# A change to a kernel

A Trainium2 kernel in raw Bass. Each change is traced through the code before it is run; then its result is given, and at the end why.

## The inputs

The reference program's inputs, by name, type and shape:

~~~text
x: float32 [6250, 256]
src: int32 [100000]
dst: int32 [100000]
edge_weight: float32 [100000]
L0_mix_W_qk: float32 [2, 256, 256]
L0_mix_b_qk: float32 [2, 256]
L0_mix_W_v: float32 [256, 256]
L0_mix_b_v: float32 [256]
L0_mix_gamma: float32 [256]
L0_mix_beta: float32 [256]
L0_ffn_gamma: float32 [256]
L0_ffn_beta: float32 [256]
L0_ffn_Wr: float32 [256, 8]
L0_ffn_br: float32 [8]
L0_ffn_W1: float32 [8, 256, 512]
L0_ffn_b1: float32 [8, 512]
L0_ffn_W2: float32 [8, 512, 256]
L0_ffn_b2: float32 [8, 256]
~~~

## The kernel

This version passes the check below. Parts that the changes do not touch are left out, as marked.

~~~python
from contextlib import ExitStack
import concourse.bass as bass
from concourse import mybir
F32 = mybir.dt.float32
BF16 = mybir.dt.bfloat16
I32 = mybir.dt.int32
U32 = mybir.dt.uint32
ALU = mybir.AluOpType
ACT = mybir.ActivationFunctionType
AX_X = mybir.AxisListType.X
P = 128
PI = 3.141592653589793
MAGIC = 12582912.0
TURN_HI = 6.28125
TURN_MID = 0.0019350051879882812
TURN_LO = 2.0 * PI - TURN_HI - TURN_MID
def gnn_layer(nc, x, src, dst, edge_weight, W_qk, b_qk, W_v, b_v, bn_gamma, bn_beta,
              gamma, beta, Wr, br, W1, b1, W2, b2, out):
    N, D = x.shape
    NE = src.shape[0]
    NX, _, H = W1.shape
    KB = D // P
    NT = (N + P - 1) // P
    FULL = N // P
    TAIL = N - FULL * P
# ... lines 26 to 31 stand in the diff
    CAP = P - 1
    G = 4
    NOROW = 512.0
    LEVELS = 6
    NEWT = 2 * LEVELS
# ... lines 37 to 50 left out
    assert EP * EL == NE and EL % BL == 0 and TAIL and D == 2 * P and H % P == 0 and MT <= P and 4 <= EARLY < LEAST and 3 * (EARLY - 1) >= NT - 1
    ctx = ExitStack()
    with ctx:
# ... lines 54 to 59 left out
        incl_d = dram("incl_d", [NB, BL])
        incl_out = incl_d.rearrange("(p c) l -> p (c l)", p=EP)
        ends_d = dram("ends_d", [EP, NB // EP])
        rec_d = dram("rec_d", [NE, REC])
        send_d = dram("send_d", [2 * HALF, DM])
        first_d = dram("first_d", [N, D])
        R1 = sb("R1", [P, NT * DM])
# ... lines 67 to 91 left out
        i_f, j_f, g_i, g_j, cnt, incl, theta, turn = [prep(EL, parts=EP) for _ in range(8)]
        i_raw, j_raw = incl.bitcast(I32), cnt.bitcast(I32)
        rec = prep(EL, REC, parts=EP)
# ... lines 95 to 102 left out
        rows = chunk(G, BL)
# ... lines 104 to 118 left out
        LmI = chunk(G, P)
        Yt = chunk(G, P)
# ... lines 121 to 133 left out
        bvB = soft(D)
        addrow = Pacc.rearrange("p k d -> p (k d)")[:, 0:DC]
        addhi = Pacc.rearrange("p k d -> p (k d)")[:, DC:DC + DC // 2].bitcast(BF16)
        turned0 = soft(KB, D)
        late = Carve(R4)
# ... lines 139 to 144 stand in the diff
        xm = [moe(DM) for _ in range(2)]
        xmT = [moe(D) for _ in range(2)]
        hT = [moe(H // P, P) for _ in range(2)]
        yb = [moe(D) for _ in range(2)]
        rebuilt = [moe(D) for _ in range(2)]
# ... lines 150 to 200 left out
        poff = sb("poff", [P, 1])
# ... lines 202 to 242 left out
        o1 = [bank[h][:, 0:2 * P].rearrange("p (c n) -> p c n", c=2) for h in range(2)]
        o2 = [bank[2 + h][:, 0:2 * P].rearrange("p (c n) -> p c n", c=2) for h in range(2)]
        gb = [bank[5 + h].rearrange("p (c n) -> p c n", c=2) for h in range(2)]
        TB, apV, misc = bank[4], bank[5], bank[7]
        apM = [bank[6][:, 0:D], bank[5][:, D:2 * D]]
# ... lines 248 to 254 stand in the diff
                  "w_loaded bias_loaded ends_ready pads0 pads1 zeros_out entry_ready entry_psum tiles_ready top_sent next_sent gates_ok xt0 xt1 xm0 xm1 dest_ready back_own "
                  "xmT_psum xmT_done w1_own b1_loaded h_psum hT_done y_psum y_done ysc0 ysc1 "
                  "first0 first1 mixed u_done v_own t_done wexp_need wexp_done x_own r_own t_own "
                  "scan_ok angles_ok xstats_ok pn_ok pT_ok lamstats_ok bn_ok hits_own M_ready comb_moved addrow_ok addparts_ok parts_made dve_settled pool_settled idx_set empty_group swap_ready swapped").split():
            S[n] = sem("s_" + n)
# ... lines 260 to 264 left out
            def link(ins):
                n[0] += 1
                ins.then_inc(s, 1)
                eng.wait_ge(s, n[0])
            link.n = n
            return link
        def at_least(eng, s, v):
            if not isinstance(v, int) or v > 0:
# ... lines 273 to 278 stand in the diff
        a_tgt, a_oth, a_cs, a_co, a_lim, a_single = [ahead_fld[:, i, :] for i in range(6)]
        posA, posB = pos[:, 0, :], pos[:, 1, :]
        c_t, c_o, c_cs, c_co, c_last = [cur[:, i, :] for i in range(5)]
        PERF = 7
        def spread_into(k):
            return misc if isinstance(k, int) else TB
        def reach(lv):
            return 2 << lv
# ... lines 287 to 298 left out
        def _(sp):
# ... lines 300 to 302 left out
            for half, part in enumerate("ab"):
                sp.dma_start(x_all[:, 4 * half:4 * half + 4, :], xg_src[:, 4 * half:4 * half + 4, :]).then_inc(S["xld0" + part], 16)
# ... lines 305 to 310 left out
            for dstt, s in ((wq, W_qk[0]), (wv, W_v)):
                sp.dma_start(dstt, s.rearrange("(k p) e -> p k e", p=P)).then_inc(S["wload"], 16)
            sp.dma_start(wr_s[:, :, :], Wr.rearrange("(k p) e -> p k e", p=P)).then_inc(S["wload"], 16)
            for dstt, s in ((bq_c, b_qk[0]), (bng_c, bn_gamma), (bnb_c, bn_beta), (gam_c, gamma), (bet_c, beta)):
                with nc.allow_non_contiguous_dma(reason="one column of a small vector"):
                    sp.dma_start(dstt[:, :], s.rearrange("(k p) -> p k", p=P)).then_inc(S["wload"], 16)
            for dstt, s, n in ((bvB, b_v, D), (brB, br, NX)):
                sp.dma_start(dstt[:, :], bcast_row(s, n)).then_inc(S["wload"], 16)
            with nc.allow_non_contiguous_dma(reason="one column of a small vector"):
# ... lines 320 to 334 stand in the diff
            for e in range(NX):
                if e:
                    sp.wait_ge(S["w_loaded"], 32 * e)
                sp.dma_start(w1s[:, e], W1[e].rearrange("(k p) h -> p k h", p=P)).then_inc(S["w_loaded"], 16)
                sp.dma_start(w2s[:, e], W2[e].rearrange("(k p) d -> p k d", p=P)).then_inc(S["w_loaded"], 16)
# ... lines 340 to 383 left out
        def _(pool):
            link = chain(pool, S["pool"])
            TSp, TTp = nc.gpsimd.tensor_scalar, nc.gpsimd.tensor_tensor
# ... lines 387 to 422 left out
                                    allow_small_or_imprecise_dtypes=True))
            link(nc.gpsimd.tensor_scalar(sought[:, :], sought[:, :], 0.5, None, ALU.add))
            link(nc.gpsimd.tensor_scalar(minsub[:, :], prow[:, :], float(P - 1), None, ALU.is_ge))
            link(nc.gpsimd.tensor_scalar(maxsub[:, :], prow[:, :], 1.0, None, ALU.is_ge))
# ... lines 427 to 432 stand in the diff
            link(TSp(g_i, i_f, float(D), None, ALU.is_ge))
            link(TSp(g_j, j_f, float(D), None, ALU.is_ge))
            link(TTp(incl, g_i, g_j, ALU.add))
            TSp(cnt, incl, -1.0, 2.0, ALU.mult, ALU.add).then_inc(S["cnt_ready"], 1)
            link(TSp(rec[:, :, 0], i_f, float(D - 1), None, ALU.min))
            link(TSp(rec[:, :, 2], j_f, float(D - 1), None, ALU.min))
            link(nc.gpsimd.tensor_copy(rec[:, :, 6], g_i))
            link(TTp(rec[:, :, 1], rec[:, :, 2], rec[:, :, 0], ALU.subtract))
            link(TTp(g_j, i_f, j_f, ALU.subtract))
            link(TSp(rec[:, :, 7], g_j, 0.0, None, ALU.is_equal))
# ... lines 443 to 454 stand in the diff
            link(TSp(turn, theta, 0.0, None, ALU.max))
            link(TSp(part_turn, theta, 0.0, None, ALU.min))
            link(TTp(turn, turn, part_turn, ALU.subtract))
            link(TSp(turn, turn, -1.0, PI / 2, ALU.mult, ALU.add))
# ... lines 459 to 463 left out
            def gather_blocks(k):
                pool.wait_ge(S["blk_seen"], k + 1)
                settle(pool)
                nc.gpsimd.tensor_copy(sought_in[:, :], sought[:, :])
                found_by(k, 1, TSp(found[:, 0, :], seen[:, 0, :], 0.5, NB / 2.0, ALU.mult, ALU.add))
                found_by(k, 2, TSp(found[:, 1, :], found[:, 0, :], float(NB - 1), None, ALU.min))
                nc.gpsimd.tensor_copy(idx[:, 0, :], found[:, 1, :]).then_inc(S["idx_set"], 1)
                pool.wait_ge(S["idx_set"], k * 2 + 1)
                settle(pool)
                TSp(sought[:, :], sought[:, :], float(CAP * G), None, ALU.add).then_inc(S["sought_next"], 1)
                for g in range(G):
                    nc.gpsimd.indirect_dma_start(
                        out=rows[:, g, :], out_offset=None, in_=incl_d,
                        in_offset=bass.IndirectOffsetOnAxis(ap=idx[:, 0, g:g + 1], axis=0)).then_inc(S["rows_in"], 16)
            def gather_steps(k):
                pool.wait_ge(S["pos_seen"], k + 1)
                at_least(pool, S["flds_own"], k * PERF)
                settle(pool)
                TSp(found[:, 0, :], found[:, 1, :], float(BL), BL / 2.0, ALU.mult, ALU.add)
                found_by(k, 3, TSp(found[:, 2, :], seen[:, 1, :], 0.5, None, ALU.mult))
                found_by(k, 4, nc.gpsimd.tensor_tensor(found[:, 2, :], found[:, 2, :], found[:, 0, :], ALU.add))
                TSp(idx[:, 1, :], found[:, 2, :], float(NE - 1), None, ALU.min).then_inc(S["idx_set"], 1)
                pool.wait_ge(S["idx_set"], k * 2 + 2)
                settle(pool)
                for g in range(G):
                    nc.gpsimd.indirect_dma_start(
                        out=recs[:, g, :], out_offset=None, in_=rec_d,
                        in_offset=bass.IndirectOffsetOnAxis(ap=idx[:, 1, g:g + 1], axis=0)).then_inc(S["recs_in"], 16)
            def fields(k):
                def level(i, last):
                    last.then_inc(S["flds_own"], 1)
                    pool.wait_ge(S["flds_own"], k * PERF + i)
                    settle(pool)
                r_i, r_d, r_j, r_c, r_s, r_n, r_g, r_e = [recs[:, :, i] for i in range(REC)]
                pool.wait_ge(S["recs_in"], k * (16 * G) + 16 * G)
                at_least(pool, S["taken"], k)
                at_least(pool, S["TB_psum"], k)
                settle(pool)
                level(1, TTp(sub, slotnum[:, :], r_n, ALU.subtract))
                TSp(v1, sub, minsub[:, :], None, ALU.is_ge)
                TSp(v2, sub, maxsub[:, :], None, ALU.is_le)
                TSp(v3, slotnum[:, :], total[:, :], None, ALU.is_lt)
                TSp(a_lim, sub, -1.0, prow[:, :], ALU.mult, ALU.add)
                level(2, TTp(isj, sub, r_g, ALU.add))
                TTp(v1, v1, v2, ALU.mult)
                TSp(sg, isj, 2.0, -1.0, ALU.mult, ALU.add)
                TTp(twin, isj, r_e, ALU.mult)
                level(3, TTp(dj, isj, r_d, ALU.mult))
                TTp(v1, v1, v3, ALU.mult)
                TTp(a_oth, r_j, dj, ALU.subtract)
                TTp(sg, r_s, sg, ALU.mult)
                TTp(twin, twin, r_e, ALU.subtract)
                level(4, TTp(a_tgt, dj, r_i, ALU.add))
                TSp(a_single, twin, 1.0, None, ALU.add)
                TTp(a_cs, r_c, v1, ALU.mult)
                TTp(a_co, sg, v1, ALU.mult)
                level(5, TSp(a_tgt, a_tgt, -NOROW, None, ALU.add))
                level(6, TTp(a_tgt, a_tgt, v1, ALU.mult))
                TSp(slotnum[:, :], slotnum[:, :], float(CAP * G), None, ALU.add)
# ... lines 523 to 535 stand in the diff
            nc.gpsimd.memset(keep[:, :, :], 1.0)
            nc.gpsimd.tensor_copy(col0b, col0[:, :])
            nc.gpsimd.tensor_scalar(ident2, ident[:, :], 2.0, None, ALU.mult)
# ... lines 539 to 547 stand in the diff
                fields(k + 2)
                gather_steps(k + 3)
                gather_blocks(k + 4)
            pool.wait_ge(S["recs_in"], n * (16 * G) + 3 * 16 * G)
            settle(pool)
# ... lines 553 to 556 left out
            for i in range(3):
                part = addparts[32 * i:32 * i + 1, :]
                pl(nc.gpsimd.tensor_copy(addhi, addrow))
                pl(nc.gpsimd.tensor_copy(part, addhi[32 * i:32 * i + 1, :]))
                if i < 2:
                    pl(TTp(addrow, addrow, addhi, ALU.subtract))
# ... lines 563 to 573 left out
            def send_back(i, b, into):
                pool.wait_ge(S["y_done"], i + 3)
                settle(pool)
                nc.gpsimd.indirect_dma_start(
                    out=into, out_offset=bass.IndirectOffsetOnAxis(ap=dest_now[b][:, :], axis=0),
                    in_=yb[b], in_offset=None, bounds_check=N - 1, oob_is_err=False).then_inc(S[f"ysc{b}"], 16)
            def fetch_first(i, b, n):
                pool.wait_ge(S["dest_ready"], i + 1)
                at_least(pool, S["mixed"], n)
# ... lines 583 to 614 left out
                send_back(last * 2 + b, b, out)
            pairs = pool.value_load(pairs_i[0:1, 1:2], min_val=2 * LEAST, max_val=MT // 2)
            for b in range(2):
                pool.wait_ge(S[f"ysc{b}"], pairs * 16)
                settle(pool)
# ... lines 620 to 628 stand in the diff
                t0, t1 = BATCH[i]
                nc.scalar.activation(stdv[:, t0:t1], mv[:, t0:t1, 1], ACT.Sqrt, bias=eps).then_inc(S["act"], 1)
            def norm_rows(q, b, W=GRP):
                nt, r = (W + P - 1) // P, W % P or P
                at_least(act, S["mix_psum"], q - 2)
# ... lines 634 to 638 left out
            def search(k, gs):
                at_least(act, S["sought_next"], k)
                for g in gs:
                    last = nc.scalar.activation(junk[:, g, :], ends, ACT.Sign, bias=sought[:, g:g + 1], scale=-1.0,
                                                accum_out=seen[:, 0, g:g + 1])
                if gs[-1] == G - 1:
                    last.then_inc(S["blk_seen"], 1)
            def search_in(k, gs):
                act.wait_ge(S["rows_in"], k * (16 * G) + 16 * G)
                for g in gs:
                    last = nc.scalar.activation(rows[:, g, :], rows[:, g, :], ACT.Sign, bias=sought_in[:, g:g + 1], scale=-1.0,
                                                accum_out=seen[:, 1, g:g + 1])
                if gs[-1] == G - 1:
                    last.then_inc(S["pos_seen"], 1)
            def turned_in(q, W=GRP):
                act.wait_ge(S["xT_psum"], q + 1)
                for kb in range(KB):
                    last = nc.scalar.activation(xnT[:, kb, bass.ds(q * GRP, W)], bank[kb][:, 0:W], ACT.Copy)
                last.then_inc(S["xT_done"], 1)
            def exps(q, W=GRP):
                act.wait_ge(S["ebias_ready"], q + 1)
                at_least(act, S["exT_psum"], q)
# ... lines 661 to 665 left out
            def mix_step(q, b):
                norm_rows(q + 2, (b + 2) % 3, TAIL if isinstance(q, int) and q + 2 == NG12 else GRP)
                turned_in(q + 2, TAIL if isinstance(q, int) and q + 2 == NG12 else GRP)
# ... lines 669 to 677 left out
            mix_step(0, 0)
            exps(1)
            mix_step(1, 1)
# ... lines 681 to 683 left out
            mix_step(2, 2)
            exps(3)
            mix_step(3, 0)
# ... lines 687 to 689 left out
            search(0, range(G))
            act.wait_ge(S["rstd_ready"], 4)
            for q in range(4, NG12 - 1):
                mix_step(q, q % 3)
                exps(q + 1)
                if q == 4:
                    act.wait_ge(S["angles_ok"], 1)
# ... lines 697 to 712 stand in the diff
                act.wait_ge(S["V_psum"], k * G + (g + 1))
                nc.scalar.activation(Vs[:, :], apV[:, 0:D], ACT.Copy).then_inc(S["V_done"], 1)
            def moved_GT(k):
                for h in range(2):
                    act.wait_ge(S["GT_psum"], k * 2 + (h + 1))
                    nc.scalar.activation(GT[:, 2 * h:2 * h + 2, :], gb[h], ACT.Copy).then_inc(S["GT_done"], 1)
            def better(k, lv):
                into = Yt if lv < LEVELS - 1 else Jt
                d = reach(lv)
                if lv == LEVELS - 1:
                    act.wait_ge(S["Jt_own"], k + 1)
# ... lines 724 to 729 stand in the diff
            def scaled(k, which, gs):
                act.wait_ge(S["Ot_ready" if which else "Rt_ready"], k + 1)
                if which == 0:
                    act.wait_ge(S["GT_psum"], k * 2 + 2)
                else:
                    act.wait_ge(S["B_ready"], k + 1)
                into, ones_, by = ((Bmat, Rt, c_cs), (Both, Ot, c_co))[which]
                for g in gs:
                    last = nc.scalar.activation(into[:, g, :], ones_[:, g, :], ACT.Copy, scale=by[:, g:g + 1])
                last.then_inc(S["scaled_rows"], 1)
            def last_writes(k):
                act.wait_ge(S["Rt_ready"], k + 1)
                act.wait_ge(S["M_psum"], k * (2 * G) + 2 * G)
                for g in range(G):
                    last = nc.scalar.activation(STm[:, g, :], Rt[:, g, :], ACT.Copy, scale=c_last[:, g:g + 1])
                last.then_inc(S["ST_ready"], 1)
            act.sem_inc(S["Y_done"], 2)
            act.wait_ge(S["empty_group"], 1)
# ... lines 748 to 753 stand in the diff
                search(k + 4, (2, 3))
                scaled(k, 0, (0, 1))
                better(k, 1)
                search_in(k + 3, (0, 1))
                apply_v(k, 1)
                scaled(k, 0, (2, 3))
                better(k, 2)
                search_in(k + 3, (2, 3))
# ... lines 762 to 778 left out
            nc.scalar.activation(comb[:, :, 0:D], bank[0].rearrange("p (a b) -> p a b", a=KB), ACT.Copy).then_inc(S["comb_moved"], 1)
            def norms(q, nt=4, r=P):
# ... lines 781 to 783 left out
                for t in range(at, at + nt):
                    last = nc.scalar.activation(squares[0:r, t - at, :], row_all[0:r, t, 0:D], ACT.Square, bias=row_all[0:r, t, MEAN:MEAN + 1], scale=-1.0,
# ... lines 786 to 812 left out
            def moe_gelu(i, b):
                e = act.value_load(ttab[0:1, 0, bass.ds(i, 1)], min_val=0, max_val=NX - 1)
                at_least(act, S["y_psum"], i)
# ... lines 816 to 838 left out
        def _(dve):
# ... lines 840 to 856 left out
            def scales(i):
                dve.wait_ge(S["act"], i + 1)
                t0, t1 = BATCH[i]
                own(nc.vector.reciprocal(rstd[:, t0:t1], stdv[:, t0:t1]))
                STT(nmr[:, t0:t1], mv[:, t0:t1, 0], -1.0, rstd[:, t0:t1], ALU.mult, ALU.mult).then_inc(S["rstd_ready"], 1)
            row_stats("xld0a", 0, 4).then_inc(S["xstats_ok"], 1)
            scales(0)
            row_stats("xld0b", 4, 8)
            row_stats("xld1", 8, 16).then_inc(S["xstats_ok"], 1)
            scales(1)
# ... lines 867 to 871 left out
            def maxima(q, W=GRP):
# ... lines 873 to 878 left out
                at_least(dve, S["exp_done"], q)
                TT(new_m[:, :], run_m[:, :], grp_m[:, :], ALU.max).then_inc(S["dve"], 1)
                dve.wait_ge(S["dve"], n0 + 2)
                TT(dm[:, :], run_m[:, :], new_m[:, :], ALU.subtract)
                TT(ebias[:, :], bk_c[:, :], new_m[:, :], ALU.subtract).then_inc(S["dve"], 1)
                dve.wait_ge(S["dve"], n0 + 3)
                nc.vector.tensor_copy(run_m[:, :], new_m[:, :])
                TT(ebias[:, :], ebias[:, :], bk_c[:, :], ALU.subtract).then_inc(S["ebias_ready"], 1)
# ... lines 887 to 898 left out
            def weighted_sum(q):
                dve.wait_ge(S["mix_psum"], q + 1)
# ... lines 901 to 903 left out
                last.then_inc(S["mix_acc"], 1)
            def mix_step(q, b):
                const = isinstance(q, int)
                if not const or q > 0:
                    weighted_sum(q - 1)
                turned_exps(q, TAIL if const and q == NG12 else GRP)
                if not const or q + 1 <= NG12:
                    maxima(q + 1, TAIL if const and q + 1 == NG12 else GRP)
            dve.wait_ge(S["keys_loaded"], 32)
            maxima(0)
# ... lines 914 to 929 stand in the diff
            scales(3)
            def mix_steps(lo, hi):
                with loop(dve, lo, hi) as k:
                    for b in range(3):
                        mix_step(k * 3 + (b + 1), (b + 1) % 3)
# ... lines 935 to 947 left out
            def take_fields(k):
                dve.wait_ge(S["flds_ready"], k + 1)
                nc.vector.tensor_copy(fld[:, 0:6, :].rearrange("p a g -> p (a g)"), ahead_fld.rearrange("p a g -> p (a g)"))\
                    .then_inc(S["taken"], 1)
                dve.wait_ge(S["taken"], k + 1)
# ... lines 953 to 971 left out
                STT(cob, posB, 0.0, co, ALU.is_equal, ALU.mult)
                dve.wait_ge(S["marks_ready"], k + 1)
            def other_part(k):
                for g in range(G):
# ... lines 976 to 981 stand in the diff
            def find_last(k):
                dve.wait_ge(S["D_psum"], k + 1)
                STT(lastw, misc[:, G * KB:G * KB + G], 0.0, single, ALU.is_equal, ALU.mult).then_inc(S["swap_ready"], 1)
# ... lines 985 to 990 stand in the diff
                dve.wait_ge(S["swap_ready"], k + 1)
                dve.wait_ge(S["ST_ready"], k + 1)
                for dst_, s_ in ((c_t, tgt), (c_o, oth), (c_cs, csb), (c_co, cob), (c_last, lastw)):
                    nc.vector.tensor_copy(dst_, s_)
                nc.vector.tensor_copy(last16, lastw).then_inc(S["swapped"], 1)
                dve.wait_ge(S["swapped"], k + 1)
            def factor(k, lv):
                for hf in range(2):
                    dve.wait_ge(S["o1_psum"], k * NEWT + (2 * lv + hf + 1))
                    w = P - reach(lv)
                    TT(Wc[:, 2 * hf:2 * hf + 2, 0:w], o1[hf][:, :, 0:w], over_tiles(ident2[:, 0:w], 2),
                       ALU.add).then_inc(S["W_done"], 1)
# ... lines 1003 to 1010 left out
            def rows_read(k):
                dve.wait_ge(S["scaled_rows"], k * 4 + 4)
                TT(Bmat[:, :, :], Bmat[:, :, :], Both[:, :, :], ALU.add).then_inc(S["B_ready"], 1)
            def apply_m(k, g):
                for kb in range(KB):
                    dve.wait_ge(S["M_psum"], k * (2 * G) + (2 * g + kb + 1))
                    last = STT(Mrot[:, kb, :], Mrot[:, kb, :], keep[:, g, kb:kb + 1], apM[kb], ALU.mult, ALU.add)
                last.then_inc(S["M_done"], 1)
            def kept(k):
                dve.wait_ge(S["M_done"], k * G + (G + 1))
# ... lines 1021 to 1032 stand in the diff
            find_latest(0)
            mark_latest(0)
            mix_step(NG12, NG12 % 3)
            other_part(0)
            build_L(0)
            weighted_sum(NG12)
            dve.wait_ge(S["M_ready"], 1)
            dve.wait_ge(S["mix_acc"], NG12 + 1)
            dve.sem_inc(S["M_done"], 1)
# ... lines 1042 to 1045 left out
            with loop(dve, 0, n) as k:
                k1 = k + 1
                swap(k)
                take_fields(k1)
                slot_masks(k1)
# ... lines 1051 to 1053 left out
                find_hits(k1, (0, 1))
                factor(k, 1)
                apply_m(k, 0)
                find_hits(k1, (2, 3))
                factor(k, 2)
                find_latest(k1)
                apply_m(k, 1)
                factor(k, 3)
                mark_latest(k1)
# ... lines 1063 to 1072 stand in the diff
            link = chain(dve, S["setup_dve"])
            dve.wait_ge(S["wload"], 16 * 10)
            for kb in range(KB):
                last = TS(wrg[:, kb, :], wr_s[:, kb, :], gam_c[:, kb:kb + 1], None, ALU.mult)
            last.then_inc(S["wrg_ok"], 1)
            link(nc.vector.reciprocal(rsum[:, :], ssum[:, :]))
            dve.wait_ge(S["mix_acc"], NG12 + 1)
# ... lines 1080 to 1108 left out
            for kb in range(KB):
                last = TS(lam[:, kb, :], lam[:, kb, :], mvl[:, kb, 0:1], small[:, 8 + kb:9 + kb], ALU.subtract, ALU.mult)
# ... lines 1111 to 1133 left out
            dve.wait_ge(S["M_done"], n * G + (G + 1))
# ... lines 1135 to 1176 left out
            def choose(q, nt=4, r=P):
# ... lines 1178 to 1186 left out
                TT(topd[0:r, first_tile(q):first_tile(q) + nt], top[0:r, 0:nt, 1], top[0:r, 0:nt, 0], ALU.subtract)
# ... lines 1188 to 1213 left out
            tl(TT(upto[:, :], base18[:, :], start18[:, :], ALU.subtract))
# ... lines 1215 to 1220 left out
            tl(STT(ntile[:, :, NX], pairs12[:, :], 2.0, tiles12[:, :], ALU.mult, ALU.subtract))
# ... lines 1222 to 1247 left out
            def numbers_back(i, b, k):
                dve.wait_ge(S["dest_ready"], i + 1)
                at_least(dve, S[f"ysc{b}"], k * 16)
# ... lines 1251 to 1256 left out
            def expert_columns(i, b):
                e = expert_of(i)
                at_least(dve, S["h_psum"], (i - 1) * 2)
# ... lines 1260 to 1319 left out
        def _(pe):
            link = chain(pe, S["pe"])
            mm, tr = nc.tensor.matmul, nc.tensor.transpose
# ... lines 1323 to 1330 left out
            def keys(q, W=GRP):
                pe.wait_ge(S["xT_done"], q + 1)
                at_least(pe, S["exp_done"], q)
                for db in range(KB):
                    for kb in range(KB):
                        last = mm(bank[2 + db][:, 0:W], wk[:, kb, db * P:(db + 1) * P],
# ... lines 1337 to 1345 left out
            def weigh(q, b, W=GRP):
                nt, r = (W + P - 1) // P, W % P or P
                pe.wait_ge(S["exT_done"], q + 1)
                at_least(pe, S["mix_acc"], q)
                for kb in range(KB):
                    for t in range(nt):
                        last = mm(bank[6][:, kb * D:(kb + 1) * D], exT[0:r, t, kb * P:(kb + 1) * P], xng[b][0:r, t, :],
                                  start=(t == 0), stop=(t == nt - 1))
                last.then_inc(S["mix_psum"], 1)
            def mix_step(q, b):
                const = isinstance(q, int)
                turn_exps(q, TAIL if const and q == NG12 else GRP)
                if not const or q + 1 <= NG12:
                    keys(q + 1, TAIL if const and q + 1 == NG12 else GRP)
                if not const or q + 2 <= NG12:
                    turn_in(q + 2, (b + 2) % 3, TAIL if const and q + 2 == NG12 else GRP)
                weigh(q, b, TAIL if const and q == NG12 else GRP)
            turn_in(0, 0)
            pe.wait_ge(S["keys_loaded"], 32)
            keys(0)
# ... lines 1366 to 1375 stand in the diff
                    for b in range(3):
                        mix_step(k * 3 + (b + 1), (b + 1) % 3)
            mix_steps(1, (NG12 - 3) // 3)
            def spread_targets(k):
                pe.wait_ge(S["flds_ready"], k + 1)
                for g in range(G):
                    last = mm(spread_into(k)[:, g * P:(g + 1) * P], tb16[:, g:g + 1].broadcast_to([P, P]), identb[:, :],
                              start=True, stop=True)
                last.then_inc(S["TB_psum"], 1)
            def apply_v(k, g):
                pe.wait_ge(S["M_done"], k * G + (g + 1))
                pe.wait_ge(S["GT_done"], k * 2 + (g // 2 + 1))
                for kb in range(KB):
                    last = mm(apV[:, 0:D], GT[:, g, kb * P:(kb + 1) * P], Mrot[:, kb, :], start=(kb == 0), stop=(kb == KB - 1))
                last.then_inc(S["V_psum"], 1)
            def apply_m(k, g):
                pe.wait_ge(S["V_done"], k * G + (g + 1))
# ... lines 1393 to 1395 left out
                for rb in range(KB):
                    mm(apM[rb], STm[:, g, rb * P:(rb + 1) * P], Vs[:, :], start=True, stop=True).then_inc(S["M_psum"], 1)
            def turn_L(k):
                pe.wait_ge(S["Lready"], k + 1)
                for g in range(G):
                    last = tr(TB[:, g * P:(g + 1) * P], LmI[:, g, :], ident[:, :])
                last.then_inc(S["LT_psum"], 1)
            def count_later(k):
                pe.wait_ge(S["marks_ready"], k + 1)
                for g in range(G):
                    last = mm(misc[:, G * KB + g:G * KB + g + 1], seenat[:, g, :], onesb[:, 0:1], start=True, stop=True)
                last.then_inc(S["D_psum"], 1)
            def count_writes(k):
                pe.wait_ge(S["Rt_ready"], k + 1)
                for g in range(G):
                    for kb in range(KB):
                        mm(misc[:, g * KB + kb:g * KB + kb + 1], Rt[:, g, kb * P:(kb + 1) * P], last16[:, g:g + 1],
                           start=True, stop=True)
            def transform(k):
                pe.wait_ge(S["M_done"], k * G + 1)
                pe.wait_ge(S["B_ready"], k + 1)
                for g in range(G):
                    if g % 2 == 0:
                        pe.wait_ge(S["Y_done"], k * NEWT + (g // 2 + 1))
                    for kb in range(KB):
                        last = mm(gb[g // 2][:, g % 2, kb * P:(kb + 1) * P], Bmat[:, g, kb * P:(kb + 1) * P], Jt[:, g, :],
                                  start=True, stop=True)
                    if g % 2:
                        last.then_inc(S["GT_psum"], 1)
            def residual(k, lv):
                for hf in range(2):
                    if lv == 0:
                        pe.wait_ge(S["Y_ready"], k + 1)
# ... lines 1429 to 1436 stand in the diff
                    pe.wait_ge(S["W_done"], k * NEWT + (2 * lv + hf + 1))
                    if lv == 0:
                        pe.wait_ge(S["Y_done"], k * NEWT + (hf + 1))
                    d = reach(lv)
# ... lines 1441 to 1448 stand in the diff
            count_later(0)
            n = pe.value_load(n_groups_i[0:1, 0:1], min_val=1, max_val=4 * NE)
            with loop(pe, 0, n) as k:
                transform(k)
                residual(k, 0)
                spread_targets(k + 1)
# ... lines 1455 to 1466 left out
                apply_m(k, 2)
                residual(k, 4)
                apply_v(k, 3)
                better(k, 4)
                apply_m(k, 3)
# ... lines 1472 to 1479 stand in the diff
            for src_, bk in ((Pacc, 0), (wq, 1)):
                for a in range(KB):
                    for b in range(KB):
                        last = tr(bank[bk][:, b * D + a * P:b * D + (a + 1) * P], src_[:, a, b * P:(b + 1) * P], ident[:, :])
            last.then_inc(S["pe"], 1)
            apply_v(n, 0)
            def values(db):
                for kb in range(KB):
                    last = mm(bank[2][:, db * D:(db + 1) * D], PT[:, kb, db * P:(db + 1) * P], wv[:, kb, :],
# ... lines 1489 to 1496 left out
            for kb in range(KB):
                mm(bank[3][:, 0:NX], ones[:, :], wrg[:, kb, :], start=(kb == 0), stop=(kb == KB - 1))
            for kb in range(KB):
                mm(bank[3][:, NX:2 * NX], bet_c[:, kb:kb + 1].broadcast_to([P, P]), wr_s[:, kb, :], start=(kb == 0), stop=(kb == KB - 1))
# ... lines 1501 to 1504 left out
            for rb in range(KB):
                for kb in range(KB):
                    mm(bank[3][:, 2 * NX + rb:2 * NX + rb + 1], bn[:, kb, rb * P:(rb + 1) * P], bq_c[:, kb:kb + 1],
                       start=(kb == 0), stop=(kb == KB - 1))
            for kb in range(KB):
                last = mm(bank[2][:, 0:D], bq_c[:, kb:kb + 1].broadcast_to([P, P]), bn[:, kb, :],
# ... lines 1511 to 1513 left out
            for ib in range(KB):
                for kb in range(KB):
                    last = mm(bank[0][:, ib * D:(ib + 1) * D], wqT[:, kb, ib * P:(ib + 1) * P], bn[:, kb, :],
# ... lines 1517 to 1519 left out
            for a in range(KB):
                last = mm(bank[7][:, 0:NX], add_c[:, a:a + 1].broadcast_to([P, P]), comb[:, a, D + NX:AVG],
# ... lines 1522 to 1524 left out
            for rb in range(KB):
                for kb in range(KB):
                    last = mm(bank[1][:, rb * D:(rb + 1) * D], bn[:, kb, rb * P:(rb + 1) * P], wqT[:, kb, :],
                              start=(kb == 0), stop=(kb == KB - 1))
            last.then_inc(S["pe"], 1)
            pe.wait_ge(S["M_done"], n * G + (G + 1))
# ... lines 1531 to 1535 left out
            for ib in range(KB):
                for a in range(KB):
                    last = mm(bank[6][:, ib * NX:(ib + 1) * NX], turned0[:, a, ib * P:(ib + 1) * P], comb[:, a, D + NX:AVG],
# ... lines 1539 to 1542 left out
            def sum_pe(q, h):
# ... lines 1544 to 1547 left out
                for t in range(2 * h, min(2 * h + 2, nt)):
                    into = sums[j % 3][0:r, t % 2, :]
                    mm(into, onesb[0:96, 0:r], addparts[:, :], start=True, stop=False)
                    for kb in range(KB):
                        at = (first_tile(q) + t) * P
                        last = mm(into, xnT[:, kb, at:at + r], comb[:, kb, :], start=False, stop=(kb == KB - 1))
                last.then_inc(S["x2_psum"], 1)
            def rank_pe(q):
                pe.wait_ge(S["msk_ready"], q + 1)
                mm(bank[6][:, 0:5 * 2 * NR], trib[:, :], ohb[:, :, :].rearrange("p t e -> p (t e)"), start=True, stop=False)
                for t in range(4):
                    last = mm(bank[6][:, (t + 1) * 2 * NR:5 * 2 * NR].rearrange("p (t e) -> p t e", e=2 * NR), onesb[:, :],
# ... lines 1560 to 1578 left out
            def turn_x(i, b, uses):
                pe.wait_ge(S[f"xm{b}"], uses * 16 + 16)
                at_least(pe, S["xmT_done"], i - 1)
# ... lines 1582 to 1584 left out
            def first_product(i, b):
                pe.wait_ge(S["xmT_done"], i + 1)
                pe.wait_ge(S["w1_own"], i + 1)
                at_least(pe, S["hT_done"], i)
                for c in range(H // P):
                    for kb in range(KB):
                        last = mm(bank[2 + 2 * b + c // 2][:, (c % 2) * P:(c % 2 + 1) * P], w1c[b][:, kb, c * P:(c + 1) * P],
# ... lines 1592 to 1594 left out
            def second_product(i, b):
# ... lines 1596 to 1598 left out
                for c in range(H // P):
                    last = mm(bank[6 + b][:, 0:D], hT[b][:, c, :],
# ... lines 1601 to 1620 left out
_INS = ["x", "src", "dst", "edge_weight", "L0_mix_W_qk", "L0_mix_b_qk", "L0_mix_W_v", "L0_mix_b_v", "L0_mix_gamma",
# ... lines 1622 to 1638 left out
~~~

## The check

Each version is built for the chip and then run in the instruction-level simulator with its race detector on. The run must end, and the outputs must be finite and agree with the reference within bounds. A version can fail by a data race, a semaphore race, a deadlock, NaN or inf, wrong values, a read of memory that it has not written, or a refusal by the build. The simulator fills memory that was never written with NaN and refuses most reads of bytes that still belong to an earlier tile.

## Change 1, to the kernel above

~~~diff
--- before.py
+++ after.py
@@ -26,6 +26,7 @@
     EPS = 1e-5
     EP = 125
     EL = NE // EP
+    EVEN = EP - EP % 16
     BL = 200
     NB = NE // BL
     REC = 8
@@ -139,6 +140,7 @@
         xt = [late(4, D) for _ in range(2)]
         squares = late(4, D)
         PT, lam = [squares[:, 2 * i:2 * i + 2, :] for i in range(2)]
+        Lleft = squares[:, 3, :].rearrange("p (g n) -> p g n", g=G)
         moe = Carve(R2)
         b2B = moe(NX, D)
         w1c = [moe(KB, H) for _ in range(2)]
@@ -248,7 +250,7 @@
         S = {}
         for n in ("const consts tables edges keys_loaded wload xld0a xld0b xld1 xld2 xld3 xld4 xld5 xld_tail sines cnt_ready poff_ready counts_own dve act pool pe recs_out ends_in "
                   "xn_ready xT_psum xT_done keys_psum ebias_ready exp_done exT_psum exT_done "
-                  "mix_psum mix_acc LT_psum o1_psum W_done o2_psum Y_done Jt_own V_psum V_done M_psum M_done "
+                  "mix_psum mix_acc LT_psum o1_psum W_done o2_psum Y_done Jt_own Lleft_own V_psum V_done M_psum M_done "
                   "blk_seen rows_in pos_seen recs_in sought_next found_own flds_own flds_ready taken Ot_ready scaled_rows TB_psum marks_ready Lready B_own B_ready GT_psum GT_done Rt_ready ST_ready Y_ready D_psum D_done "
                   "incl_out ends_out rec_out rstd_ready stats_own setup_dve ngroups combT_ok comb_pe comb_dve parts_own setup_own wrg_ok x2_psum x2_done "
                   "std_need squared std_done scl_ready z_ready msk_ready rank_psum slot_ready "
@@ -273,6 +275,8 @@
                 eng.wait_ge(s, v)
         def settle(eng):
             eng.sem_inc(S["dve_settled"] if eng is nc.vector else S["pool_settled"], 1)
+        def parts_of(v):
+            return v[0:EVEN], v[EVEN:EP]
         def bcast_row(ap, n):
             return ap.rearrange("(a n) -> a n", a=1).broadcast_to([P, n])
         tgt, oth, cs, co, lim, single, csb, cob, lastw, sub, v1, v2, v3, isj, sg, twin, dj = [fld[:, i, :] for i in range(17)]
@@ -320,15 +324,18 @@
                 sp.dma_start(b1c[:, :, :].rearrange("p e c -> p (e c)"), b1.rearrange("e (c p) -> p (e c)", p=P)).then_inc(S["b1_loaded"], 16)
             sp.wait_ge(S["recs_out"], 1)
             with nc.allow_non_contiguous_dma(reason="four words per partition"):
-                sp.dma_start(ends_d, incl.rearrange("p (c l) -> p c l", l=BL)[:, :, BL - 1]).then_inc(S["ends_out"], 16)
-            sp.dma_start(incl_out, incl[:, :]).then_inc(S["incl_out"], 16)
-            sp.wait_ge(S["ends_out"], 16)
+                for into, out_of in zip(parts_of(ends_d), parts_of(incl.rearrange("p (c l) -> p c l", l=BL)[:, :, BL - 1])):
+                    sp.dma_start(into, out_of).then_inc(S["ends_out"], 16)
+            sp.wait_ge(S["ends_out"], 32)
             sp.wait_ge(S["xn_ready"], 3)
             sp.dma_start(ends, ends_d.rearrange("a b -> (a b)").rearrange("(o n) -> o n", o=1).broadcast_to([P, NB])).then_inc(S["ends_in"], 16)
+            for into, out_of in zip(parts_of(incl_out), parts_of(incl[:, :])):
+                sp.dma_start(into, out_of).then_inc(S["incl_out"], 16)
             sp.wait_ge(S["sines"], 2)
-            sp.dma_start(rec_d.rearrange("(p l) r -> p (l r)", p=EP), rec.rearrange("p l r -> p (l r)")).then_inc(S["rec_out"], 16)
-            sp.wait_ge(S["rec_out"], 16)
-            sp.wait_ge(S["incl_out"], 16)
+            for into, out_of in zip(parts_of(rec_d.rearrange("(p l) r -> p (l r)", p=EP)), parts_of(rec.rearrange("p l r -> p (l r)"))):
+                sp.dma_start(into, out_of).then_inc(S["rec_out"], 16)
+            sp.wait_ge(S["rec_out"], 32)
+            sp.wait_ge(S["incl_out"], 32)
             sp.wait_ge(S["mix_acc"], NG12 + 1)
             sp.wait_ge(S["recs_in"], 3 * 16 * G)
             sp.wait_ge(S["rows_in"], 4 * 16 * G)
@@ -427,6 +434,8 @@
             link(nc.gpsimd.tensor_scalar(start18[:, :], base18[:, :], 0.5 - P / 2, None, ALU.add))
             pool.wait_ge(S["const"], 7)
             pool.sem_inc(S["tables"], 1)
+            for dstt, s in ((i_raw, src), (j_raw, dst), (theta, edge_weight)):
+                nc.gpsimd.dma_start(dstt, s.rearrange("(p l) -> p l", p=EP)).then_inc(S["edges"], 16)
             pool.wait_ge(S["edges"], 48)
             link(nc.gpsimd.tensor_copy(i_f, i_raw))
             link(nc.gpsimd.tensor_copy(j_f, j_raw))
@@ -443,12 +452,11 @@
             part_turn = i_f
             link(TSp(turn, theta, 1.0 / (2 * PI), MAGIC, ALU.mult, ALU.add))
             link(TSp(turn, turn, -MAGIC, None, ALU.add))
+            pool.wait_ge(S["scan_ok"], 1)
+            pool.wait_ge(S["poff_ready"], 1)
+            link(TSp(incl, incl, poff[0:EP, :], None, ALU.add))
+            TTp(rec[:, :, 5], incl, cnt, ALU.subtract).then_inc(S["recs_out"], 1)
             for part in (TURN_HI, TURN_MID, TURN_LO):
-                if part == TURN_MID:
-                    pool.wait_ge(S["scan_ok"], 1)
-                    pool.wait_ge(S["poff_ready"], 1)
-                    link(TSp(incl, incl, poff[0:EP, :], None, ALU.add))
-                    TTp(rec[:, :, 5], incl, cnt, ALU.subtract).then_inc(S["recs_out"], 1)
                 link(TSp(part_turn, turn, -part, None, ALU.mult))
                 link(TTp(theta, theta, part_turn, ALU.add))
             link(TSp(theta, theta, 3.1415925, -3.1415925, ALU.min, ALU.max))
@@ -523,13 +531,16 @@
                 level(7, TSp(a_tgt, a_tgt, NOROW, None, ALU.add))
                 nc.gpsimd.tensor_copy(tb16, a_tgt).then_inc(S["flds_ready"], 1)
             pool.wait_ge(S["ngroups"], 1)
-            pool.wait_ge(S["incl_out"], 16)
+            pool.wait_ge(S["incl_out"], 32)
             n = pool.value_load(n_groups_i[0:1, 0:1], min_val=1, max_val=4 * NE)
             gather_blocks(0)
-            pool.wait_ge(S["rec_out"], 16)
+            pool.wait_ge(S["rec_out"], 32)
             gather_steps(0)
             gather_blocks(1)
             fields(0)
+            gather_steps(1)
+            gather_blocks(2)
+            fields(1)
             pool.wait_ge(S["xn_ready"], NG12 + 1)
             nc.gpsimd.memset(Bmat[:, :, :], 0.0)
             nc.gpsimd.memset(Jt[:, :, :], 0.0)
@@ -539,9 +550,6 @@
             nc.gpsimd.memset(STm[:, :, :], 0.0).then_inc(S["empty_group"], 1)
             pool.wait_ge(S["empty_group"], 1)
             pool.sem_inc(S["B_ready"], 1)
-            gather_steps(1)
-            gather_blocks(2)
-            fields(1)
             gather_steps(2)
             gather_blocks(3)
             with loop(pool, 0, n) as k:
@@ -620,9 +628,6 @@
         @block.scalar
         def _(act):
             eps, eps_sq = small[:, 0:1], small[:, 12:13]
-            act.wait_ge(S["xld0b"], 16)
-            for dstt, s in ((i_raw, src), (j_raw, dst), (theta, edge_weight)):
-                act.dma_start(dstt, s.rearrange("(p l) -> p l", p=EP)).then_inc(S["edges"], 16)
             act.wait_ge(S["consts"], 1)
             def deviations(i):
                 act.wait_ge(S["xstats_ok"], i + 1)
@@ -697,16 +702,16 @@
                     nc.scalar.activation(rec[:, :, 4], theta[:, :], ACT.Sin).then_inc(S["sines"], 1)
                     nc.scalar.activation(rec[:, :, 3], turn[:, :], ACT.Sin).then_inc(S["sines"], 1)
                 if q == 5:
+                    search_in(0, range(G))
+                if q == 6:
                     search(1, range(G))
-                if q == 6:
-                    search_in(0, range(G))
+                if q == 7:
+                    search(2, range(G))
                 if q == 8:
-                    search(2, range(G))
-                if q == 9:
                     search_in(1, range(G))
             search(3, range(G))
+            search_in(2, range(G))
             exps(NG12, TAIL)
-            search_in(2, range(G))
             act.wait_ge(S["ngroups"], 1)
             n = act.value_load(n_groups_i[0:1, 0:1], min_val=1, max_val=4 * NE)
             def apply_v(k, g):
@@ -724,6 +729,9 @@
                 for hf in range(2):
                     act.wait_ge(S["o2_psum"], k * NEWT + (2 * lv + hf + 1))
                     nc.scalar.activation(into[0:P - d, 2 * hf:2 * hf + 2, d:P], o2[hf][0:P - d, :, d:P], ACT.Copy).then_inc(S["Y_done"], 1)
+            def left_of_L(k):
+                act.wait_ge(S["Lready"], k + 1)
+                nc.scalar.activation(Lleft[:, :, :], LmI[:, :, 0:P // 2], ACT.Copy).then_inc(S["Lleft_own"], 1)
             def inverse_so_far(k):
                 act.wait_ge(S["Y_done"], k * NEWT + (2 * LEVELS))
                 nc.scalar.activation(Jt[:, :, :], Yt[:, :, :], ACT.Copy).then_inc(S["Jt_own"], 1)
@@ -748,6 +756,7 @@
             act.sem_inc(S["ST_ready"], 1)
             with loop(act, 0, n) as k:
                 moved_GT(k)
+                left_of_L(k)
                 search(k + 4, (0, 1))
                 better(k, 0)
                 apply_v(k, 0)
@@ -914,16 +923,16 @@
             row_stats("xld2", 16, 24)
             mix_step(0, 0)
             row_stats("xld3", 24, 32).then_inc(S["xstats_ok"], 1)
-            mix_step(1, 1)
-            scales(2)
             dve.wait_ge(S["cnt_ready"], 1)
             nc.vector.tensor_tensor_scan(incl, ones[0:EP, 0:1].broadcast_to([EP, EL]), cnt, 0.0, ALU.mult, ALU.add)\
                 .then_inc(S["scan_ok"], 1)
+            mix_step(1, 1)
+            scales(2)
             row_stats("xld4", 32, 40)
-            mix_step(2, 2)
             dve.wait_ge(S["pe"], 1)
             nc.vector.tensor_copy(poff[:, :], misc[:, 0:1]).then_inc(S["poff_ready"], 1)
             nc.vector.tensor_copy(total[:, :], misc[:, 1:2]).then_inc(S["counts_own"], 1)
+            mix_step(2, 2)
             row_stats("xld5", 40, 48)
             tail_stats().then_inc(S["xstats_ok"], 1)
             mix_step(3, 0)
@@ -976,6 +985,7 @@
                     last = STT(othpart[:, g, :], seenat[:, G + g, :], co[:, g:g + 1], ident[:, :], ALU.mult, ALU.subtract)
                 done(k, 4, last)
             def build_L(k):
+                at_least(dve, S["Lleft_own"], k)
                 for g in range(G):
                     last = STT(LmI[:, g, :], seenat[:, g, :], cs[:, g:g + 1], othpart[:, g, :], ALU.mult, ALU.add)
                 last.then_inc(S["Lready"], 1)
@@ -985,6 +995,7 @@
             def first_guess(k):
                 dve.wait_ge(S["LT_psum"], k + 1)
                 at_least(dve, S["Jt_own"], k)
+                at_least(dve, S["o2_psum"], k * NEWT)
                 TT(Yt[:, :, :], TB[:, :].rearrange("p (g n) -> p g n", g=G),
                    ident2.rearrange("p (a n) -> p a n", a=1).broadcast_to([P, G, P]), ALU.add).then_inc(S["Y_ready"], 1)
             def swap(k):
@@ -1021,12 +1032,12 @@
                 TS(keep[:, :, :], misc[:, 0:G * KB].rearrange("p (g k) -> p g k", g=G), -1.0, 1.0, ALU.mult,
                    ALU.add).then_inc(S["D_done"], 1)
                 dve.wait_ge(S["D_done"], k + 1)
+            take_fields(0)
             mix_step(NG12 - 2, (NG12 - 2) % 3)
             for kb in range(KB):
                 last = nc.vector.tensor_copy(Mrot[:, kb, kb * P:(kb + 1) * P], ident[:, :])
             last.then_inc(S["M_ready"], 1)
             dve.wait_ge(S["xn_ready"], NG12 + 1)
-            take_fields(0)
             slot_masks(0)
             find_hits(0, range(G))
             mix_step(NG12 - 1, (NG12 - 1) % 3)
@@ -1063,10 +1074,10 @@
                 apply_m(k, 2)
                 factor(k, 4)
                 other_part(k1)
-                rows_read(k)
+                build_L(k1)
                 apply_m(k, 3)
                 factor(k, 5)
-                build_L(k1)
+                rows_read(k)
                 find_last(k1)
                 kept(k)
                 first_guess(k1)
@@ -1366,10 +1377,10 @@
             turn_in(1, 1)
             mix_step(0, 0)
             mix_step(1, 1)
-            mix_step(2, 2)
             pe.wait_ge(S["scan_ok"], 1)
             mm(misc[:, 0:1], tri[0:EP, :], incl[:, EL - 1:EL], start=True, stop=True)
             mm(misc[:, 1:2], ones[0:EP, :], incl[:, EL - 1:EL], start=True, stop=True).then_inc(S["pe"], 1)
+            mix_step(2, 2)
             mix_step(3, 0)
             def mix_steps(lo, hi):
                 with loop(pe, lo, hi) as k:
@@ -1429,8 +1440,11 @@
                     else:
                         pe.wait_ge(S["Y_done"], k * NEWT + (2 * lv + hf + 1))
                     w = P - reach(lv)
+                    if lv == LEVELS - 1 and hf == 0:
+                        pe.wait_ge(S["Lleft_own"], k + 1)
+                    L = LmI if lv < LEVELS - 1 else Lleft
                     for g in (2 * hf, 2 * hf + 1):
-                        last = mm(o1[hf][:, g % 2, 0:w], Yt[:, g, :], LmI[:, g, 0:w], start=True, stop=True)
+                        last = mm(o1[hf][:, g % 2, 0:w], Yt[:, g, :], L[:, g, 0:w], start=True, stop=True)
                     last.then_inc(S["o1_psum"], 1)
             def better(k, lv):
                 for hf in range(2):
@@ -1441,8 +1455,8 @@
                     for g in (2 * hf, 2 * hf + 1):
                         last = mm(o2[hf][0:P - d, g % 2, d:P], Wc[:, g, 0:P - d], Yt[:, g, d:P], start=True, stop=True)
                     last.then_inc(S["o2_psum"], 1)
+            spread_targets(0)
             mix_step(NG12 - 2, (NG12 - 2) % 3)
-            spread_targets(0)
             mix_step(NG12 - 1, (NG12 - 1) % 3)
             mix_step(NG12, NG12 % 3)
             turn_L(0)
@@ -1472,8 +1486,8 @@
                 residual(k, 5)
                 count_writes(k)
                 count_later(k + 1)
+                turn_L(k + 1)
                 better(k, 5)
-                turn_L(k + 1)
             transform(n)
             pe.wait_ge(S["wload"], 16 * 10)
             pe.wait_ge(S["pn_ok"], 1)
~~~

### Trace

1. Hunks in order.
 - EVEN = 125 - 13 = 112.
 - `Lleft` views `squares[:, 3, :]` as 4 x 64.
 - New semaphore `Lleft_own`; new helper `parts_of`.
 - SP: ends, incl and rec stores are each split in two, counts become 32, and incl moves after the `ends` load.
 - Pool: issues the edge loads; the prefix step moves ahead of the angle loop; waits become 32; `gather_steps(1)`, `gather_blocks(2)`, `fields(1)` move ahead of `xn_ready`.
 - Act: loses the edge loads and the `xld0b` wait; searches move; gains `left_of_L`.
 - DVE: scan, `poff` copy and `take_fields(0)` move earlier; `build_L` and `rows_read` swap; two new `at_least` waits.
 - PE: scan matmuls and `spread_targets(0)` move earlier; level 5 reads `Lleft`; `turn_L` goes ahead of `better(k, 5)`.

2. Splits. `parts_of` gives partitions 0:112 and 112:125, both sides sliced alike, so the two pieces cover 125 rows. Two DMAs at 16 each make 32, and `sp.wait_ge(S["ends_out"], 32)` is the full count, so no partial arrival can satisfy it. The Trainium skill's DMA page says only the full count means all data landed. The printed waits on `incl_out` and `rec_out` are 32 too. Partition 112 as a DMA start breaks no stated rule.

3. Does the later incl store lose its source? Pool writes `incl` before `recs_out`, and SP waits for that. The next printed Pool work on the gathers waits `incl_out` 32. The act wait before `search(0)` is in left-out lines. No printed writer of `incl` follows `recs_out`.

4. Edge loads on Pool. Destinations `i_raw`, `j_raw`, `theta` are first read after `pool.wait_ge(S["edges"], 48)`, the sum of three loads. The dtypes go through I32 bitcasts, as before. The dropped act wait on `xld0b`: x tiles 4 to 7 are normalised with rstd from `scales(1)`, which DVE issues after `row_stats("xld0b", 4, 8)`. Any valid use of that rstd follows the load; the act wait for it is left out.

5. Prefix chain, deadlock question. DVE runs the scan after `mix_step(0)`, needing `cnt_ready`; Pool reaches that from the edges alone. PE waits `scan_ok` after `mix_step(1)`; DVE does the scan before its own `mix_step(1)`, so the scan does not need PE step 1. DVE waits `pe` 1 after `mix_step(1)`, and PE gives it before `mix_step(2)`. Pool then gets `poff_ready`. PE's read of `incl[:, EL - 1:EL]` finishes before Pool changes `incl`, because Pool waits `poff_ready`, which follows `pe`. In Pool, `link` waits between the add and the `rec[:, :, 5]` subtract. The angle loop writes `part_turn` (`i_f`) and `theta`, which that subtract does not touch. Acyclic.

6. Act searches. `mix_step(9)` is the last looped step if NG12 is 12 (48 full tiles in groups of four, and a tail), so q runs 4 to 10 and all the cases q = 4..8 occur.
 - q=5: `search_in(0)` needs rows_in 64 from `gather_blocks(0)`, which needs blk_seen 1 (`search(0)` before q=4), `ngroups` and incl_out 32.
 - q=6: `search(1)` needs sought_next 1.
 - q=7: `search(2)` needs sought_next 2 from `gather_blocks(1)`, which needs pos_seen 1 and blk_seen 2.
 - q=8: `search_in(1)` needs rows_in 128.
 - After: `search(3)` needs sought_next 3, which Pool gives once pos_seen is 2; `search_in(2)` needs 192.
 The setter of `ngroups` is in left-out lines. Could it sit on DVE too late for q=5? At q=5 act has done `turned_in(7)` and `exps(6)`, so DVE can complete step 6, whose `maxima(7)` needs keys(7). A setter after step 9 would already have stalled the old `search_in(0)` at q=6. With steps looped in threes, either remaining place is reachable.

7. Buffers under those searches. `gather_blocks(2)` overwrites `rows` only after `gather_steps(1)` saw pos_seen 2, so `search_in(1)` is done. `search(2)` rewrites `seen[:, 0]` after sought_next 2, which Pool raises after its reads of `seen`. `found[:, 1]` for k=2 is written after `gather_steps(1)` used k=1.

8. Early `take_fields(0)`, `spread_targets(0)`, `fields(1)`. flds_ready 1 needs blk_seen 2, from act q=6, which needs DVE and PE up to step 8 at most; both block only after step 9. `fields(1)` waits taken 1 and TB_psum 1, both now given at that point, so tb16 and ahead_fld are not overwritten under a reader. Is `fld[:, 0:6]` safe before `xn_ready` NG12+1? Its neighbours `sub` to `dj` are rows 9 to 16 of the same `fld`, written by Pool in `fields(0)` before that wait. The allocation line is left out; the printed lines give no conflict. `misc` is bank 7, and no printed mix-phase write before `spread_targets(0)` uses it but the scan sums, which DVE copied long before.

9. `Lleft`. 256 words = 4 x 64, and at level 5 reach is 64, so w = 64 and `L[:, g, 0:64]` fits. Read after write: `pe.wait_ge(S["Lleft_own"], k + 1)`. Write after read: `left_of_L(k)` follows `moved_GT(k)`, which waits GT_psum k*2+2; PE issued `transform(k)` after `residual(k-1, 5)`, and the tensor page states matmuls complete in program order. `lam` covers the same bytes, but its printed DVE work comes after the loop, past `factor(n-1, 5)`, which waits for the last `Lleft` read. What else lies in R4 is left out.

10. `LmI` under the earlier `build_L(k1)`. Readers for k are `turn_L(k)`, residual levels 0 to 4, and act's copy. `factor(k, 4)` waits o1_psum k*12+10, so level 4 is read; `at_least(dve, S["Lleft_own"], k)` with k1 covers the copy. Trip 0 in the prologue skips at 0. Level 5 no longer reads `LmI`.

11. `turn_L(k + 1)` before `better(k, 5)`. LT_psum no longer tells DVE that `better(k, 5)` has read `Yt`. Closed by `at_least(dve, S["o2_psum"], k * NEWT)`: for k1 = 1 it is 12, both halves of all six levels. Act's copy of `Yt` is covered by Jt_own. Cycle? PE waits Lready k+2 from `build_L(k1)`, issued by DVE before `apply_m(k, 3)` and `factor(k, 5)`; `better(k, 5)` then needs W_done from `factor(k, 5)`, before `first_guess`. None. TB: the old target reads by DVE `find_hits(k1)` precede `build_L`; the next `spread_targets` follows `residual(k+1, 0)`, which waits Y_ready.

12. `rows_read(k)` after `factor(k, 5)`. Residual 5 needs act's level-4 writes; act's scaled which=1 waits B_ready k+1, met by `rows_read(k-1)` or Pool's start increment. Transform(k+1) needs k+2, given before the next trip. No cycle.

13. Forecast: no fault is established in the printed lines. The riskiest access is the rewrite of `Yt` in `first_guess`, closed by the o2_psum wait; next is `Lleft` in R4, whose other tenants are left out. A pass is expected.

Verdict before the run: it passes the check (chance of passing: 82 in 100).

### Result

The version passed the check. It also gave the right result on a Trainium2 chip.

## Why change 1 passed

A near version failed with a data race:

~~~text
RaceCondition: Single-core race (core 0)
WRITE(R1) without proper synchronization with prior op READ(R1) which is PE instruction #449, but this WRITE is only synchronized with PE instructions through #448.
Prior Instruction I-5067 :  PE Matmult wait:S[s_W_done]>=R[PE_tmp_5036] out=[dt.float32@banks1_set+64:[[1024, 64], [1, 64]]] in=[dt.float32@R1_set+6148:[[12838, 128], [1, 64]], dt.float32@R1_set+6596:[[12838, 128], [1, 64]]] start_tensor_calc=True stop_tensor_calc=True tile_size=(128, 64) tile_position=(0, 0) 
[cut]
~~~

From that version to this one:

~~~diff
--- before.py
+++ after.py
@@ -996,4 +996,5 @@
                 dve.wait_ge(S["LT_psum"], k + 1)
                 at_least(dve, S["Jt_own"], k)
+                at_least(dve, S["o2_psum"], k * NEWT)
                 TT(Yt[:, :, :], TB[:, :].rearrange("p (g n) -> p g n", g=G),
                    ident2.rearrange("p (a n) -> p a n", a=1).broadcast_to([P, G, P]), ALU.add).then_inc(S["Y_ready"], 1)
~~~

The place most easily broken is the rewrite of `Yt` in `first_guess`. Before the change PE issued `better(k, 5)` and then `turn_L(k + 1)`. DVE's wait on `LT_psum` therefore also covered the reads of `Yt` in `better(k, 5)`, since the Trainium skill's TensorE page says matmuls complete in program order. The change issues `turn_L(k + 1)` first, so `LT_psum` says nothing about those reads. `at_least(dve, S["Jt_own"], k)` covers the ScalarE copy, not those reads.

The line that keeps it right is `at_least(dve, S["o2_psum"], k * NEWT)`. For k1 = 1 it asks for 12, which is two halves of all six levels.

The near version lacks only that line. Its message reports a write to R1 ordered with PE through #448 while #449 still reads. The printed matmul waits `s_W_done`, writes 64 partitions by 64 columns at offset 64, and reads 64-wide operands. That fits the first matmul of a half of `better` at level 5, where `reach` is 64. The write is likely the `Yt` write of `first_guess`, and #448 likely the last transpose of `turn_L`; the message names neither.

The rule is that a wait on a compute instruction's increment orders a write after that engine's compute instructions up to the one that raised the count, and not after the later ones. It comes from the message and the code.

The trace in hindsight. Step 11 decided it: it saw that `LT_psum` had lost its second meaning and closed the gap with the `o2_psum` wait, recounted as 12 for k1 = 1. Steps 9 and 10 also hold: `Lleft` is 4 x 64 words, level 5 reads 64 columns, and `factor(k, 4)` waits for k*12+10.

Step 6 rested on a guess about where `ngroups` is set. Steps 3, 4, 8 and 9 left open the wait before `search(0)`, the one for rstd, the allocation of `fld` and the other tenants of R4. The pass settles these for the simulated run; the chip run shows a right result, not the absence of a race.

To carry over. When a producer's signal is moved ahead of other work on the same engine, list every reader that the old signal covered by program order, and check that each overwrite of their operands now has its own wait.
